# A change to a kernel

A Trainium2 kernel in raw Bass. Each change is traced through the code before it is run; then its result is given, and at the end why.

## The inputs

From the reference program:

~~~python
kernel_name = 'mk_flamingo_gated_d2_seqx_r4_afc3c6'
~~~

The reference program's inputs, by name, type and shape:

~~~text
x: float32 [32, 100, 256]
ctx_768: float32 [32, 361, 192]
mask_BxS2_bk0: bool [32, 361]
g_xattn: float32 [2]
g_ffn: float32 [2]
L0_xattn_Wq: float32 [256, 512]
L0_xattn_Wk: float32 [192, 512]
L0_xattn_Wv: float32 [192, 512]
L0_xattn_Wo: float32 [512, 256]
L0_xattn_bo: float32 [256]
L0_ffn_moe_router: float32 [256, 8]
L0_ffn_moe_w13: float32 [8, 256, 1024]
L0_ffn_moe_w2: float32 [8, 512, 256]
L1_xattn_ln_x_g: float32 [192]
L1_xattn_ln_x_b: float32 [192]
L1_xattn_ln_l_g: float32 [256]
L1_xattn_ln_l_b: float32 [256]
L1_xattn_qn_g: float32 [64]
L1_xattn_kn_g: float32 [64]
L1_xattn_Wq: float32 [256, 256]
L1_xattn_Wkv: float32 [512, 192]
L1_xattn_Wlkv: float32 [512, 256]
L1_xattn_Wo: float32 [256, 256]
L1_xattn_bo: float32 [256]
L1_ffn_Wg: float32 [16, 256]
L1_ffn_W1: float32 [16, 256, 256]
L1_ffn_b1: float32 [16, 256]
L1_ffn_W2: float32 [16, 256, 256]
L1_ffn_b2: float32 [16, 256]
L1_ffn_W3: float32 [16, 256, 256]
L1_ffn_b3: float32 [16, 256]
~~~

## The kernel

This version passes the check below. Parts that the changes do not touch are left out, as marked.

~~~python
from contextlib import ExitStack
import numpy as np
import concourse.bass as bass
from concourse import mybir
F32 = mybir.dt.float32
I32 = mybir.dt.int32
U32 = mybir.dt.uint32
U8 = mybir.dt.uint8
ALU = mybir.AluOpType
ACT = mybir.ActivationFunctionType
AX = mybir.AxisListType.X
B, N, D = 32, 100, 256
# ... lines 13 to 33 left out
class Lane:
# ... lines 35 to 42 left out
    def wait(self, eng, rnd, event):
# ... lines 44 to 47 left out
        eng.wait_ge(self.sem, value)
class Group:
# ... lines 50 to 54 left out
    def wait(self, eng, rnd, event):
        self.of[event].wait(eng, rnd, event)
def settle(eng, c):
    eng.sem_inc(c["settled"], 1)
def emit(steps, name, eng, base):
    for engine, off, fn in steps:
        if engine == name:
            fn(eng, base + off)
def run_rounds(name, eng, prologue, iteration, epilogue, rounds, unroll, head, tail):
    emit(prologue, name, eng, 0)
    for i in range(head):
        emit(iteration(i, i), name, eng, i)
    assert (rounds - head - tail) % unroll == 0
    bodies = [iteration(None, head + j) for j in range(unroll)]
    if any(e == name for body in bodies for e, _, _ in body):
        with eng.Fori(head, rounds - tail - unroll + 1, unroll) as i:
            for j, body in enumerate(bodies):
                emit(body, name, eng, i + j)
    for i in range(rounds - tail, rounds):
        emit(iteration(i, i), name, eng, i)
    emit(epilogue, name, eng, rounds)
# ... lines 76 to 115 left out
def load_expert_weights(eng, a, c, n):
    w = c["expert_w"]
    if n == 0:
        w13 = w[:, 0:E0 * 2 * 2 * F0].rearrange("p (e k f) -> p e k f", e=E0, k=2)
        w2 = w[:, E0 * 4 * F0:E0 * 4 * F0 + E0 * 4 * D].rearrange("p (e k d) -> p e k d", e=E0, k=4)
        for e in range(E0):
            eng.dma_start(w13[:, e], a["L0_ffn_moe_w13"][e].rearrange("(k p) f -> p k f", p=P)).then_inc(c["x0_ready"].sem, 16)
            eng.dma_start(w2[:, e], a["L0_ffn_moe_w2"][e].rearrange("(k p) d -> p k d", p=P)).then_inc(c["x0_ready"].sem, 16)
# ... lines 124 to 126 left out
    for e in range(E1):
        eng.dma_start(w13[:, e, :, 0:F1], a["L1_ffn_W1T"][e].rearrange("(k p) f -> p k f", p=P)).then_inc(c["x1_ready"].sem, 16)
        eng.dma_start(w13[:, e, :, F1:2 * F1], a["L1_ffn_W3T"][e].rearrange("(k p) f -> p k f", p=P)).then_inc(c["x1_ready"].sem, 16)
        eng.dma_start(w2[:, e], a["L1_ffn_W2T"][e].rearrange("(k p) d -> p k d", p=P)).then_inc(c["x1_ready"].sem, 16)
    return 3 * E1
def setup(nc, maker, a, dram, c):
    stack = ExitStack()
    with stack:
# ... lines 135 to 140 left out
        st = lane("setup_stores", ["s"], 16)
        w_ready = c["w_ready"]
        with nc.Block() as block:
# ... lines 144 to 194 left out
            def _(s):
                pool.wait(s, 0, "i")
                for n in range(2):
# ... lines 198 to 200 left out
                    for at in range(0, blocks, P):
                        m = min(P, blocks - at)
                        s.dma_start(full[at:at + m], empty[0:m].rearrange("p r c -> p (r c)")).then_inc(st.sem, 16)
                        st.seen += 1
                    s.dma_start(dram[f"xn{n}"][TOKENS:TOKENS + SPARE], zero[:, :]).then_inc(st.sem, 16)
                    s.dma_start(dram[f"acc{n}"][TOKENS:TOKENS + SPARE], zero[:, :]).then_inc(st.sem, 16)
                    st.seen += 2
                s.wait_ge(w_ready.sem, 16 * c["w_loads"])
                act.post(s.activation(c["tg"][:, :], c["gates"][:, :], ACT.Tanh), "tg")
                s.wait_ge(st.sem, 16 * st.seen)
def attention(nc, maker, a, dram, c, layer):
    L0 = layer == 0
# ... lines 213 to 223 left out
    with stack:
# ... lines 225 to 232 left out
        st = sb("st" + L, [N, 6])
# ... lines 234 to 334 left out
        def free_bank(eng, b, par, use):
# ... lines 336 to 346 left out
            (P_act if owner[prev] == "act" else P_dve).wait(eng, back, prev)
# ... lines 348 to 373 left out
        def p_norm0(steps, off, par):
            def add(e, fn):
                steps.append((e, off, fn))
            layer_norm(add, x[:, par, :], xn[:, par, :], st, mv, rstd, N_dve, N_pool,
# ... lines 378 to 433 left out
        def p_norm1(steps, off, par):
# ... lines 435 to 464 left out
            layer_norm(add, x[:, par, :], xn[:, par, :], st, mv, rstd, N_dve, N_pool,
                       ("stat", "mv", "ve", "rstd", "xn"), lambda v, b: ld_x.wait(v, b, "x"))
            layer_norm(add, xn[:, par, :], xl[:, par, :], st, mv, rstd, N_dve, N_pool,
# ... lines 468 to 516 left out
        def p_rms(steps, off, par, part):
            r, n, last = (slice(0, 3), 3, "kv1") if part == "A" else (slice(3, 5), 2, "kv3")
            qk = kv[:, par, r, 0:I1]
            def ac(s, b):
                P_act.wait(s, b, last)
                P_dve.wait(s, b - 1, "ss" + part)
                P_act.post(s.activation(sq[:, r, :], qk, ACT.Square), "sq" + part)
            def d1(v, b):
                P_act.wait(v, b, "sq" + part)
                P_dve.post(v.tensor_reduce(ss[:, r, :], sq[:, r, :].rearrange("p j (h d) -> p j h d", h=H1), AX, ALU.add),
                           "ss" + part)
            def g1(g, b):
                P_dve.wait(g, b, "ss" + part)
                settle(g, c)
                P_pool.post(g.tensor_scalar(rk[:, r, :], ss[:, r, :], 1.0 / DH, RMS_EPS ** 2, ALU.mult, ALU.max), "ms" + part)
                P_pool.wait(g, b, "ms" + part)
                P_pool.post(g.tensor_tensor(rk[:, r, :], rk[:, r, :], neghalf[0:CH, 0:1].unsqueeze(2).to_broadcast([CH, n, H1]),
                                            ALU.pow), "rk" + part)
            def d2(v, b):
                P_pool.wait(v, b, "rk" + part)
                rows = qk.rearrange("p j (h d) -> p j h d", h=H1)
                scale = rk[:, r, :].unsqueeze(3).to_broadcast([CH, n, H1, DH])
                P_dve.post(v.tensor_tensor(rows, rows, scale, ALU.mult), "kn" + part)
# ... lines 540 to 808 left out
        def load_c(steps, off, par):
            def sp(s, b):
                if L0:
                    P_pe.wait(s, b - 2, "v2")
                    ld_c.wait(s, b - 1, "c")
                    settle(s, c)
                    s.dma_start(cT[:, par, :, 0:S], a["ctxT"][b].rearrange("(k p) s -> p k s", p=CK)).then_inc(ld_c.sem, 16)
                    return
                P_pe.wait(s, b - 2, "ct1")
                settle(s, c)
                N_pool.wait(s, b - 2, "mb")
                ld_c.wait(s, b - 1, "m")
                settle(s, c)
                rows = a["ctx_768"][b]
                s.dma_start(ctx[:, par, 0:2, :], rows[0:2 * CH].rearrange("(j p) c -> p j c", p=CH)).then_inc(ld_c.sem, 16)
                s.dma_start(ctx[0:S - 2 * CH, par, 2, :], rows[2 * CH:S]).then_inc(ld_c.sem, 16)
                s.dma_start(m8[:, par, :], a["mask"][b].partition_broadcast(N)).then_inc(ld_c.sem, 16)
            steps.append(("sp", off, sp))
        WEIGH = 4
        def project(steps, off, par, part):
            for f, *args in ([[(p_xt0,), (p_k0, 0), (p_k0, 1)], [(p_q0,)], [(p_bias,), (p_k0, 2), (p_k0, 3), (p_v0, 0)],
                              [(p_v0, 1), (p_v0, 2)]] if L0 else
                             [[(p_t1,), (p_qkv1, 0), (p_qkv1, 1), (p_qkv1, 2), (p_rms, "A"), (p_qkv1, 3), (p_qkv1, 4),
                               (p_rms, "B"), (p_bias,)]])[part]:
                f(steps, off, par, *args)
        p_norm = p_norm0 if L0 else p_norm1
        def prologue():
            steps = []
            for b in range(3):
                load_x(steps, b, b % 2)
                load_c(steps, b, b % 2)
            p_norm(steps, 0, 0)
            for part in range(pairs if L0 else 1):
                project(steps, 0, 0, part)
            if L0:
                x_scores(steps, 0, 0, 0)
            p_norm(steps, 1, 1)
            return steps
        def iteration(i, par):
            par %= 2
            nxt, nx2, nx3 = (i is None or i + k < B for k in (1, 2, 3))
            prv, pr2 = (i is None or i >= k for k in (1, 2))
            steps = []
            def last(fn):
                if prv:
                    fn(steps, -1, 1 - par)
            def scores(p):
                if p < pairs:
                    x_scores(steps, 0, par, p)
                elif nxt:
                    x_scores(steps, 1, 1 - par, 0)
            def values(p):
                if p >= 0:
                    x_values(steps, 0, par, p)
                elif prv:
                    x_values(steps, -1, 1 - par, pairs - 1)
            if nx3:
                load_x(steps, 3, 1 - par)
            if L0:
                for p in range(pairs):
                    x_norm(steps, 0, par, p)
                    if nxt:
                        project(steps, 1, 1 - par, p)
                    if p == 1:
                        last(y_out)
                    if p == 3:
                        last(y_transpose)
                    scores(p + 1)
                    if p == 3:
                        last(y_route)
                    values(p - 1)
                    x_transpose(steps, 0, par, p)
                    if p == 2 and nx2:
                        p_norm(steps, 2, par)
                last(y_dispatch)
            else:
                def made(ok, fn, off, half, *args):
                    got = []
                    if ok:
                        fn(got, off, half, *args)
                    return {e: [x for x in got if x[0] == e] for e in ("pe", "dve", "act", "pool")}
                s0, s1 = (made(True, x_scores, 0, par, p) for p in range(2))
                n0, n1 = (made(True, x_norm, 0, par, p) for p in range(2))
                t0, t1 = (made(True, x_transpose, 0, par, p) for p in range(2))
                v0, v1 = made(True, x_values, 0, par, 0), made(prv, x_values, -1, 1 - par, 1)
                tr = made(nxt, p_t1, 1, 1 - par)
                q, kv0, kv1, kv2, kv3 = (made(nxt, p_qkv1, 1, 1 - par, j) for j in range(nch + 1))
                ra, rb = (made(nxt, p_rms, 1, 1 - par, part) for part in "AB")
                xbias, kt = made(nxt, p_bias, 1, 1 - par), made(True, p_qkt1, 0, par)
                norm = made(nx2, p_norm, 2, par)
                yo, yt, yr = (made(prv, fn, -1, 1 - par) for fn in (y_out, y_transpose, y_route))
                yw, yd = (made(pr2, fn, -2, par) for fn in (y_route, y_dispatch))
                for stage in (v1, tr, yd, kt, yo, s0, q, kv0, s1, yt, kv1, yr, t0, kv2, kv3, v0, t1):
                    steps += stage["pe"]
                for stage in (v1, tr, kt, q, s0, kv0, yt, s1, kv1, yr, ra, t0, kv2, kv3, rb, v0, t1):
                    steps += stage["act"]
                nd, rad, rbd, yod = norm["dve"], ra["dve"], rb["dve"], yo["dve"]
                route, weigh = yr["dve"][:-WEIGH], yw["dve"][-WEIGH:]
                def with_route(part, each):
                    for st in part:
                        steps.append(st)
                        steps.extend(route[:each])
                        del route[:each]
# ... lines 912 to 927 stand in the diff
            return steps
        def epilogue():
            steps = []
            last = (B - 1) % 2
            x_values(steps, -1, last, pairs - 1)
            if not L0:
                before = []
                y_route(before, -2, 1 - last)
                steps += [x for x in before if x[0] == "dve"][-WEIGH:]
                y_dispatch(steps, -2, 1 - last)
            for f in (y_out, y_store, y_transpose, y_route, y_dispatch):
                f(steps, -1, last)
            return steps
        def rounds(name, eng):
            run_rounds(name, eng, prologue(), iteration, epilogue(), B, 2, 4, 4)
        with nc.Block() as block:
            @block.sync
            def _(s):
                init.wait(s, 0, "i")
                rounds("sp", s)
                s.wait_ge(st_x.sem, B * 32)
            @block.scalar
            def _(s):
                init.wait(s, 0, "i")
                rounds("act", s)
            @block.vector
            def _(v):
                v.memset(qz[:, :, :, :], 0.0)
                v.memset(prob[:, :, :], 0.0)
                for e in range(experts_n):
                    v.memset(c["base"][:, e:e + 1], float(e * REGION))
                if L0:
                    v.memset(cT[:, :, :, :], 0.0)
                else:
                    v.memset(ctx[:, :, :, :], 0.0)
                    v.memset(mb[:, :, 0:N], 0.0)
                    v.memset(mb[:, :, N:CH], NEG)
                    v.memset(mb[:, :, CH + S:K1], NEG)
                    v.memset(gmax[:, :], -1.0)
                    v.tensor_scalar(c["token"][:, :], c["token"][:, :], float(-TOKENS), None, ALU.add)
                init.post(v.memset((vv if L0 else kv)[:, :, :, :], 0.0), "i")
                init.wait(v, 0, "i")
                rounds("dve", v)
            @block.tensor
            def _(t):
                init.wait(t, 0, "i")
                rounds("pe", t)
            @block.gpsimd
            def _(g):
                init.wait(g, 0, "i")
                rounds("pool", g)
                g.wait_ge(st_s.sem, B * topk * 16)
        for g in (N_dve, N_pool, P_dve, P_act, P_pool, P_pe, X_pool, Y_pe, Y_dve, Y_act, Y_pool, X_pe, X_dve, X_act):
            for l in g.lanes if isinstance(g, Group) else [g]:
                assert l.seen % len(l.events) == 0, l.events
def experts(nc, maker, a, dram, c, layer):
    L0 = layer == 0
    L = str(layer)
    E, topk, F = (E0, TOP0, F0) if L0 else (E1, TOP1, F1)
    NT = most_tiles(E, topk)
    table, acc, xn_rows = dram[f"table{layer}"], dram[f"acc{layer}"], dram[f"xn{layer}"]
    ident = c["ident"]
    w = c["expert_w"]
    w13 = w[:, 0:E * 4 * F].rearrange("p (e k f) -> p e k f", e=E, k=2)
    w2 = w[:, E * 4 * F:E * 4 * F + E * (F // P) * D].rearrange("p (e k d) -> p e k d", e=E, k=F // P)
    KF = F // P
    LOOK = 3
    NTX = NT + LOOK + 1
    RING = 8
    stack = ExitStack()
    with stack:
        sb, ps, lane = maker(stack)
        psX = ps("psX" + L, [P, 512])
        psG = ps("psG" + L, [P, 2, 512])
        psU = ps("psU" + L, [P, 2, 512])
        psH = ps("psH" + L, [P, 512])
        psD = ps("psD" + L, [P, 2, 512])
        slots = sb("slots" + L, [P, RING, 2], I32)
        slot_w = slots[:, :, 1].bitcast(F32)
        xg = sb("xg" + L, [P, 4, D])
# ... lines 1008 to 1034 left out
        def slots_loaded(eng, j, r):
            eng.wait_ge(ld_s[r % 4], (j - r % 4) * 4 + 16)
# ... lines 1037 to 1062 left out
        def up(steps, off, r, part):
            pst, lan = ((psG, pe_g), (psU, pe_u))[part]
            def t1(t, j):
                act_xt.wait(t, j, "xt")
                if L0:
                    (act_g if part == 0 else dve_h).wait(t, j - 2, "g" if part == 0 else "h")
                else:
                    dve_h.wait(t, j - 2, "pre")
                e = expert["up"]
                for k in range(2):
                    mm = t.matmul(pst[:, r % 2, :], xT[:, r % 2, k, :], w13[:, bass.ds(e, 1), k, part * 512:(part + 1) * 512],
                                  start=k == 0, stop=k == 1)
                lan.post(mm, "gu"[part])
            steps.append(("pe", off, t1))
            if L0 and part == 0:
                def a1(s, j):
                    pe_g.wait(s, j, "g")
                    dve_h.wait(s, j - 2, "h")
                    act_g.post(s.activation(gate[:, r % 2, :], psG[:, r % 2, :], ACT.Silu), "g")
                steps.append(("act", off, a1))
            elif L0:
                def d1(v, j):
                    pe_u.wait(v, j, "u")
                    act_g.wait(v, j, "g")
                    pe_th.wait(v, j - 2, "th")
                    dve_h.post(v.tensor_tensor(hid[:, r % 2, :], psU[:, r % 2, :], gate[:, r % 2, :], ALU.mult), "h")
                steps.append(("dve", off, d1))
            else:
                def d0(v, j):
                    e = v.value_load(tile_e[0:1, bass.ds(j, 1)], min_val=0, max_val=E - 1)
                    pe_g.wait(v, j, "g")
                    dve_h.post(v.tensor_tensor(pre[:, r % 2, :], psG[:, r % 2, :],
                                               bias[:, bass.ds(e, 1), 0:2, :].rearrange("p e k f -> p (e k f)"), ALU.add), "pre")
                def a1(s, j):
                    dve_h.wait(s, j, "pre")
                    act_g.post(s.activation(gate[:, r % 2, :], pre[:, r % 2, 0:F], ACT.Silu), "g")
                def d1(v, j):
                    act_g.wait(v, j, "g")
                    pe_th.wait(v, j - 2, "th")
                    dve_h.post(v.tensor_tensor(hid[:, r % 2, :], pre[:, r % 2, F:2 * F], gate[:, r % 2, :], ALU.mult), "h")
                steps += [("dve", off, d0), ("act", off, a1), ("dve", off, d1)]
        def th(steps, off, r):
            def t1(t, j):
                dve_h.wait(t, j, "h")
                act_h.wait(t, j - 1, "h")
                for k in range(KF):
                    mm = t.transpose(psH[:, k * P:(k + 1) * P], hid[:, r % 2, k * P:(k + 1) * P], ident[:, :])
                pe_th.post(mm, "th")
            def a1(s, j):
                pe_th.wait(s, j, "th")
                pe_o.wait(s, j - 2, "o")
                act_h.post(s.activation(hT[:, r % 2, :, :], psH[:, 0:F].rearrange("p (k n) -> p k n", k=KF), ACT.Copy), "h")
            steps += [("pe", off, t1), ("act", off, a1)]
        def down(steps, off, r):
            def t1(t, j):
                act_h.wait(t, j, "h")
                dve_y.wait(t, j - 2, "y" if L0 else "yb")
                e = expert["down"]
                for k in range(KF):
                    mm = t.matmul(psD[:, r % 2, 0:D], hT[:, r % 2, k, :], w2[:, bass.ds(e, 1), k, :], start=k == 0, stop=k == KF - 1)
                pe_o.post(mm, "o")
            def d1(v, j):
                src = psD[:, r % 2, 0:D]
                if L0:
                    pe_o.wait(v, j, "o")
                if not L0:
                    e = v.value_load(tile_e[0:1, bass.ds(j, 1)], min_val=0, max_val=E - 1)
                    pe_o.wait(v, j, "o")
                    dve_y.post(v.tensor_tensor(yb[:, r % 2, :], src, bias[:, bass.ds(e, 1), 2, :].rearrange("p e f -> p (e f)"),
                                               ALU.add), "yb")
                    dve_y.wait(v, j, "yb")
                    src = yb[:, r % 2, :]
                sc.wait(v, j - 2, "s")
                dve_y.post(v.tensor_scalar(y[:, r % 2, :], src, slot_w[:, r:r + 1], None, ALU.mult), "y")
            def po(g, j):
                dve_y.wait(g, j, "y")
                sc.wait(g, j - 1, "s")
                settle(g, c)
                g.indirect_dma_start(acc, bass.IndirectOffsetOnAxis(slots[:, r, 0:1].bitcast(U32), 0), y[:, r % 2, :], None,
                                     compute_op=ALU.add).then_inc(sc.sem, 16)
            steps += [("pe", off, t1), ("dve", off, d1), ("pool", off, po)]
        def prologue():
            steps = []
            gather(steps, 0, 0)
            gather(steps, 1, 1)
            gather(steps, 2, 2)
            tx(steps, 0, 0)
            which(steps, 0, "up")
# ... lines 1151 to 1156 stand in the diff
                got = []
                if ok:
                    fn(got, off, (r + off) % RING, *args)
                return {e: [x for x in got if x[0] == e] for e in ("pe", "dve", "act", "pool")}
            nxt, prv, old = i is None or i + 1 < NT, i is None or i > 0, i is None or i > 1
            ga, x = made(True, gather, LOOK), made(nxt, tx, 1)
            u0, u1 = made(nxt, up, 1, 0), made(nxt and L0, up, 1, 1)
            h, d = made(prv, th, -1), made(old, down, -2)
            steps = []
            if old:
                which(steps, -2, "down")
# ... lines 1168 to 1174 stand in the diff
            steps = []
            which(steps, -2, "down")
            down(steps, -2, (NT - 2) % RING)
            th(steps, -1, (NT - 1) % RING)
            which(steps, -1, "down")
            down(steps, -1, (NT - 1) % RING)
            return steps
        head = 4 + (NT - 4) % RING
        def rounds(name, eng):
            run_rounds(name, eng, prologue(), iteration, epilogue(), NT, RING, head, 0)
        with nc.Block() as block:
            @block.gpsimd
            def _(g):
                setup_p.post(g.iota(jj[:, :], [[1, NTX]], base=0, channel_multiplier=0, allow_small_or_imprecise_dtypes=True), "j")
                rounds("pool", g)
                g.wait_ge(sc.sem, 16 * NT)
                g.wait_ge(ga.sem, 16 * (NT + LOOK))
            @block.vector
            def _(v):
                def seq(ins, name):
                    setup_d.post(ins, name)
                    setup_d.wait(v, 0, name)
                base = c["base"][0:1, 0:E]
                for e in range(E):
                    ins = v.tensor_scalar(f[:, 0, e:e + 1], base[:, e:e + 1], float(P - 1 - e * REGION), None, ALU.add)
                seq(ins, "n")
                seq(v.tensor_copy(fi[:, 0, :], f[:, 0, :]), "i")
                seq(v.tensor_scalar(fi[:, 1, :], fi[:, 0, :], 7, None, ALU.arith_shift_right), "sh")
                seq(v.tensor_copy(f[:, 1, :], fi[:, 1, :]), "f")
                seq(v.tensor_copy(f[:, 2, 0:1], f[:, 1, 0:1]), "cum")
                for e in range(1, E):
                    v.tensor_tensor(f[:, 2, e:e + 1], f[:, 2, e - 1:e], f[:, 1, e:e + 1], ALU.add).then_inc(cum.sem, 1)
                    v.wait_ge(cum.sem, e)
                setup_p.wait(v, 0, "j")
                seq(v.tensor_tensor(ge[:, :, :], jj[:, :].unsqueeze(2).to_broadcast([1, NTX, E]),
                                    f[:, 2, :].unsqueeze(1).to_broadcast([1, NTX, E]), ALU.is_ge), "ge")
                seq(v.tensor_reduce(tf[:, 0, :], ge[:, :, :], AX, ALU.add), "e")
                seq(v.tensor_tensor(ge[:, :, :], ge[:, :, :], f[:, 1, :].unsqueeze(1).to_broadcast([1, NTX, E]), ALU.mult), "tb")
                seq(v.tensor_reduce(tf[:, 1, :], ge[:, :, :], AX, ALU.add), "tbs")
                seq(v.tensor_tensor(tf[:, 2, :], jj[:, :], tf[:, 1, :], ALU.subtract), "tr")
                seq(v.tensor_scalar(tf[:, 2, :], tf[:, 2, :], float(P), None, ALU.mult), "tr2")
                seq(v.scalar_tensor_tensor(tf[:, 1, :], tf[:, 0, :], float(REGION), tf[:, 2, :], ALU.mult, ALU.add), "row")
                v.tensor_copy(tile_r[:, :], tf[:, 1, :])
                seq(v.tensor_scalar(tile_e[:, :], tf[:, 0, :], float(E - 1), None, ALU.min), "done")
                if not L0:
                    v.wait_ge(ld_b.sem, 16 * 3)
                rounds("dve", v)
            @block.sync
            def _(s):
                if not L0:
                    for k, n in enumerate(("b1", "b3", "b2")):
                        s.dma_start(bias[:, :, k, :], a[f"L1_ffn_{n}"].partition_broadcast(P)).then_inc(ld_b.sem, 16)
                setup_d.wait(s, 0, "done")
                def load(j, r):
                    sc.wait(s, j - RING, "s")
                    settle(s, c)
                    if not isinstance(j, int) or j >= 4:
                        slots_loaded(s, j - 4, r)
                    settle(s, c)
                    row = s.value_load(tile_r[0:1, bass.ds(j, 1)], min_val=0, max_val=table.shape[0] - P)
                    s.dma_start(slots[:, r, :], table[bass.ds(row, P), :]).then_inc(ld_s[r % 4], 16)
                total = NT + LOOK
                first = RING + total % RING
                for j in range(first):
                    load(j, j % RING)
                with s.Fori(first, total - RING + 1, RING) as j:
                    for k in range(RING):
                        load(j + k, (first + k) % RING)
            @block.scalar
            def _(s):
                rounds("act", s)
            @block.tensor
            def _(t):
                t.wait_ge(c[f"x{layer}_ready"].sem, 16 * c[f"n_w{layer}"])
                setup_d.wait(t, 0, "done")
                rounds("pe", t)
_SAME = ["x", "ctx_768", "g_xattn", "g_ffn", "L0_xattn_Wq", "L0_xattn_Wk", "L0_xattn_Wv", "L0_xattn_Wo", "L0_xattn_bo",
         "L0_ffn_moe_router", "L0_ffn_moe_w13", "L0_ffn_moe_w2", "L1_xattn_ln_x_g", "L1_xattn_ln_x_b",
         "L1_xattn_ln_l_g", "L1_xattn_ln_l_b", "L1_xattn_qn_g", "L1_xattn_kn_g", "L1_xattn_bo",
         "L1_ffn_b1", "L1_ffn_b2", "L1_ffn_b3"]
def kernel(**inputs):
    import numpy as _np
    import concourse.bacc as _bacc
    from concourse import mybir as _mybir
    from concourse.bass_utils import run_bass_kernel_spmd as _run
    i = {k: _np.asarray(v) for k, v in inputs.items()}
    laid = {n: i[n] for n in _SAME}
    laid["ctxT"] = i["ctx_768"].transpose(0, 2, 1)
    laid["mask"] = i["mask_BxS2_bk0"]
    for n in ("L1_xattn_Wq", "L1_xattn_Wkv", "L1_xattn_Wlkv", "L1_xattn_Wo", "L1_ffn_Wg"):
        laid[n + "T"] = i[n].T
    for n in ("L1_ffn_W1", "L1_ffn_W2", "L1_ffn_W3"):
        laid[n + "T"] = i[n].transpose(0, 2, 1)
    laid = {n: _np.ascontiguousarray(v) for n, v in laid.items()}
    nc = _bacc.Bacc("TRN2", target_bir_lowering=False, num_devices=1)
    args = {n: nc.dram_tensor(f"in_{n}", v.shape, _mybir.dt.from_np(v.dtype), kind="ExternalInput").ap()
# ... lines 1271 to 1275 left out
~~~

## The check

Each version is built for the chip and then run in the instruction-level simulator with its race detector on. The run must end, and the outputs must be finite and agree with the reference within bounds. A version can fail by a data race, a semaphore race, a deadlock, NaN or inf, wrong values, a read of memory that it has not written, or a refusal by the build. The simulator fills memory that was never written with NaN and refuses most reads of bytes that still belong to an earlier tile.

## Change 1, to the kernel above

~~~diff
--- before.py
+++ after.py
@@ -912,16 +912,18 @@
                 for part in (weigh, yd["dve"], nd[:2], yod[:2], s0["dve"], yod[2:], nd[2:3], n0["dve"], nd[3:4], s1["dve"],
                              nd[4:6], n1["dve"], rad[:1]):
                     steps += part
-                with_route(nd[6:], 3)
-                with_route(rad[1:] + rbd[:1], 5)
+                with_route(nd[6:], 8)
+                with_route(rad[1:] + rbd[:1], 0)
                 steps += route
                 steps += rbd[1:]
                 ng = norm["pool"]
                 for part in (ng[:1], yo["pool"], n0["pool"], ng[1:3], n1["pool"], ra["pool"], rb["pool"], xbias["pool"],
                              ng[3:], yd["pool"]):
                     steps += part
+            if nx3 and not L0:
+                load_c(steps, 3, 1 - par)
             last(y_store)
-            if nx3:
+            if nx3 and L0:
                 load_c(steps, 3, 1 - par)
             if i == B - 4:
                 steps.append(("sp", 0, lambda s, b: c.update({f"n_w{layer}": load_expert_weights(s, a, c, layer)})))
@@ -1151,6 +1153,8 @@
             up(steps, 0, 0, 0)
             if L0:
                 up(steps, 0, 0, 1)
+            else:
+                steps.remove(next(st for st in reversed(steps) if st[0] == "act"))
             return steps
         def iteration(i, r):
             def made(ok, fn, off, *args):
@@ -1168,7 +1172,8 @@
             if nxt:
                 which(steps, 1, "up")
             steps += [st for part in (x, d, h, u0, u1) for st in part["pe"]]
-            steps += [st for part in (x, h, u0) for st in part["act"]]
+            silu = u0 if L0 else made(True, up, 0, 0)
+            steps += [st for part in ((x, h, silu) if L0 else (x, silu, h)) for st in part["act"]]
             steps += [st for part in (d, u0, u1) for st in part["dve"]] + ga["pool"] + d["pool"]
             return steps
         def epilogue():
~~~

### Trace

1. The diff, hunk by hunk.
   - Attention layer 1, DVE list: `with_route(nd[6:], 8)` replaces 3, and `with_route(rad[1:] + rbd[:1], 0)` replaces 5. This changes only the order of DVE steps on lanes N_dve, P_dve and Y_dve.
   - Attention, SP list: for layer 1, `load_c(steps, 3, 1 - par)` moves ahead of `last(y_store)`. It touches ctx, m8 and semaphore ld_c. Layer 0 keeps its order.
   - Experts prologue, layer 1: the last "act" step is removed. It touches gate and lane act_g.
   - Experts iteration, layer 1: `silu = made(True, up, 0, 0)` supplies the act step for tile i in place of tile i+1, and the act order becomes x, silu, h. It touches gate, pre, hT, act_g and act_h.

2. Hunk 1. `steps.extend(route[:each])` followed by `del route[:each]` with each=0 adds and removes nothing. `steps += route` then emits the remainder, so no step is lost or doubled. Relative order inside nd, route and ra/rb is kept, so posts within a lane that serves only one of those groups keep their order.

3. Could an earlier route step wait on something behind it? route comes from yr. Its PE and act parts sit before t0 and kv2 in both lists, and yr["pool"] is not added at all. The first route step follows nd[6] in both versions. PE and act work before yr therefore meets the same DVE prefix, and later PE and act parts of yr need nothing printed that comes after route. Pool's rb still waits `P_dve.wait(g, b, "ss" + part)`, posted by rbd[:1], whose place after nd[6:] is unchanged. The bodies of y_route and layer_norm are left out, so hidden scratch sharing cannot be judged. No printed line shows a fault.

4. Hunk 2, with numbers. At i=4 SP issues load_x(7), then load_c(7). load_c(7) waits for ct1 of round 5, mb of round 5 and ld_c of round 6. y_store(3) follows. PE's round-5 transposes belong to tr or kv in iteration 4, and mb of round 5 belongs to norm in pool iteration 3. Would either need y_store(3)? The iteration-4 users are y_out(3), y_transpose(3), y_route(3), the DVE tail of y_route(2), and y_dispatch(2). The last could need at most store 2, which iteration 3 issued. The ctx and m8 writes keep their direct waits `P_pe.wait(s, b - 2, "ct1")` and `N_pool.wait(s, b - 2, "mb")`. At i=28, nx3 is true for the last time, loading round 31; for i≥29 only y_store remains. The body of y_store is left out, and nothing printed forms a cycle.

5. Hunk 3, prologue. The last act step is a1 from `up(steps, 0, 0, 0)`, the Silu of tile 0. `steps.remove` compares tuples holding a distinct closure, so exactly that one goes. d0(0) and d1(0) stay on DVE, and d1(0) has `act_g.wait(v, j, "g")`. Iteration 0 on act issues xt(1), then Silu(0). xt(1) depends on the PE transpose of tile 1, which PE issues first in iteration 0. d1(0) is therefore released.

6. Middle trip, i=20. Act order: xt(21), Silu(20), h(19). DVE: down part of 18, d0(21), d1(21). PE: tx(21), down(18), th(19), up(21).
   - Silu(20) waits pre(20), a DVE step of iteration 19 that sits before d1(20).
   - d1(21) waits Silu(21), an act step of iteration 21, behind xt(22) and h(19).
   - h(19) needs th(19), which needs hid(19), posted by DVE in iteration 18.
   - xt(22) needs PE tx(22), after up(21). up(21) needs xt(21) and pre(19).
   - gather(22) is in pool iteration 19, behind scatter(16), whose y(16) comes from DVE iteration 18.

   Each dependency points backward, so the steady state has no cycle.

7. Buffers under the new lag. Silu(j) overwrites gate parity j%2, last read by d1(j-2). Its wait on pre(j) is on the lane that also carries h(j-2) earlier, so that read is finished. d0(j) overwrites pre parity, last read by Silu(j-2) and d1(j-2). DVE has already passed d1(j-1), which waited for g of j-1, and that follows g of j-2. Both WAR hazards are closed. The operands are those of the former Silu, so they remain legal.

8. Last trip. The guard is `nxt, prv, old = i is None or i + 1 < NT, ...`. Which value does i have at the end? `run_rounds(name, eng, prologue(), iteration, epilogue(), NT, RING, head, 0)` gives tail=0. The trailing `for i in range(rounds - tail, rounds)` is then empty, and the final trips run in the loop with `iteration(None, head + j)`. i is None there, so nxt is true even for i=NT-1.

9. Is that loop entered? head is 4+(NT-4)%8, at most 11, and NT-head is a multiple of 8. There are 32*100=3200 tokens, which is 25 tiles of 128 rows even at one expert per token, so NT exceeds 11. The loop's last start is NT-8, and its eighth body is i=NT-1.

10. In that body DVE receives u0["dve"] at offset 1: d0(NT) and d1(NT). This is the intended padding tile; `NTX = NT + LOOK + 1` and `g.wait_ge(ga.sem, 16 * (NT + LOOK))` agree that the loop runs ahead without a guard. d0(NT) can run: PE issues up(NT) from xt(NT). d1(NT) then executes `act_g.wait(v, j, "g")` with j=NT.

11. Who posts g for tile NT? Before the change, act took u0, which includes Silu(NT). Now act takes silu at offset 0: iterations 0 through NT-1 post tiles 0 through NT-1, NT posts in all. The wait for zero-based round NT needs post number NT+1. The epilogue has only `which`, `down(NT-2)`, `th(NT-1)` and `down(NT-1)`; its act step posts act_h, not act_g. No other printed line posts act_g.

12. Consequence. DVE stays at d1(NT) and never reaches its epilogue steps for y(NT-2) and y(NT-1). Pool's epilogue scatter waits on dve_y, so it stalls too, and `g.wait_ge(sc.sem, 16 * NT)` is never met. Layer 0 is unaffected, since it still uses u0 for act.

13. Weighing. The reorders of hunks 1 and 2 show no fault in printed lines. The shifted Silu is sound for every real tile but leaves the padding tile's d1 without its producer. That stall is certain on every schedule, at the end of the layer-1 experts loop. The forecast is a hang.

Verdict before the run: it deadlocks (chance of passing: 4 in 100).

### Result

The version deadlocked.

~~~text
DeadlockException: Deadlock detected!
simulate(): machine quiescent with 5 timeline(s) still parked — deadlock:
  The program has branches, so an instruction said to be still to come may never run.
  Core 0: DVE is stuck at I-12901 (EventSemaphore, just before kernel.py:1104): act_g1 (Sem194) is 115 and must be >= 116. Everything found on this core that adds to it has run; ACT I-13655 (Activation, kernel.py:1100) is the last in program order.
  Core 0: PE is stuck at I-15008 (EventSemaphore, just after kernel.py:1124): barrier_Pool_Activation_PE_DVE_SP_release (Sem97) is 0 and must be >= 1. PL I-15015 (EventSemaphore) would add 4, but comes 10 instructions after I-11906, where PL is stuck.
  Core 0: ACT is stuck at I-15006 (EventSemaphore, just after kernel.py:1116): barrier_Pool_Activation_PE_DVE_SP_release (Sem97) is 0 and must be >= 1. PL I-15015 (EventSemaphore) would add 4, but comes 10 instructions after I-11906, where PL is stuck.
  Core 0: SP is stuck at I-15012 (EventSemaphore): barrier_Pool_Activation_PE_DVE_SP_release (Sem97) is 0 and must be >= 1. PL I-15015 (EventSemaphore) would add 4, but comes 10 instructions after I-11906, where PL is stuck.
  Core 0: PL is stuck at I-11906 (EventSemaphore, just before kernel.py:1143): dve_y1 (Sem197) is 226 and must be >= 228. DVE I-12451 (TensorTensor, kernel.py:1133) adds 1 on each pass of its loop, and DVE is stuck in that loop at I-12901; 19 more instructions would add to it.
~~~

## Trying a fix

Step 11 found it. NT is 115: `act_g1` stops at 115 posts, and DVE's `d1(115)` needs 116. The `dve_y1` wait, 226 against 228, is Pool's epilogue scatter of tile 113, behind that DVE stall. The ACT epilogue has to supply Silu(NT).

~~~diff
--- before.py
+++ after.py
@@ -1181,4 +1181,8 @@
             which(steps, -2, "down")
             down(steps, -2, (NT - 2) % RING)
+            if not L0:
+                late = []
+                up(late, 0, NT % RING, 0)
+                steps += [st for st in late if st[0] == "act"]
             th(steps, -1, (NT - 1) % RING)
             which(steps, -1, "down")
~~~

The epilogue base is NT, so offset 0 adds only ACT's Silu(115), the 116th post. Its wait on `pre` of tile 115 is met by `d0(115)`, which precedes `d1(115)` on DVE. ACT's `h(114)` follows and needs neither. The wait on `pre` also orders the write of `gate` after `d1(113)` read it. The remaining risk is a count kept in left-out lines, or wrong values from the reordered attention lists, which the deadlock may have hidden. Chance of passing: 91 in 100.

The patched version passed the check.

The run confirms that the patched version ends with outputs in bounds; it was not run on a chip. The patch cures the fault: it restores the missing post and keeps all three hunks. Hunks 1 and 2 were not tested alone. "The ACT epilogue has to supply Silu(NT)" is too strong: keeping `d1` of the padding tile from being issued would also remove the wait.

## Why change 1 failed

The rule comes from the code: a wait for at least a count ends only if the increments issued on that semaphore can reach it, so on this lane, with one post per tile, the posts must reach the last tile that a wait names; posts beyond it do no harm to the wait. Before the change ACT took `u0`, as DVE did, and both reached the padding tile NT at offset 1. With no instruction left that raises the semaphore, a chip would hang too (not run).

The trace in hindsight. The forecast was right, and by the real cause. Steps 8 to 11 decided it, and step 12's Pool stall is confirmed. One side statement is false. Step 6, "Each dependency points backward": d1(21), in DVE's iteration 20, waits on Silu(21), in ACT's iteration 21, one iteration ahead. That forward link is what lacks a producer at the end. Steps 3 and 4 rested partly on left-out bodies (y_route, layer_norm, y_store); the stop in the layer 1 experts block, with the patched version passing and keeping both reorders, settles those doubts for the checker.

To carry over. When one engine's share of a software-pipelined step moves to another iteration offset, count posts and waits per lane over prologue, loop and epilogue. Include any padding trip that a None index lets through the `nxt` guard.
